# A change to a kernel

A Trainium2 kernel in raw Bass. Each change is traced through the code before it is run; then its result is given, and at the end why.

## The inputs

From the reference program:

~~~python
kernel_name = 'mk_flamingo_gated_d1_seqx_r4_ee90e2'
~~~

The reference program's inputs, by name, type and shape:

~~~text
x: float32 [4, 1024, 256]
ctx_1024: float32 [4, 77, 256]
mask_BxSxS2_ff0: float32 [4, 1024, 77]
g_xattn: float32 [1]
g_ffn: float32 [1]
L0_xattn_Wq: float32 [256, 256]
L0_xattn_Wk: float32 [256, 256]
L0_xattn_Wv: float32 [256, 256]
L0_ffn_P_w: float32 [64, 256]
L0_ffn_U1: float32 [12, 64]
L0_ffn_U2: float32 [12, 64]
L0_ffn_U3: float32 [12, 64]
L0_ffn_W1: float32 [12, 256, 256]
L0_ffn_W2: float32 [12, 256, 256]
L0_ffn_b2: float32 [12, 256]
~~~

## The kernel

This version passes the check below.

~~~python
from contextlib import ExitStack
import concourse.bass as bass
from concourse import mybir
F32 = mybir.dt.float32
F32R = mybir.dt.float32r
ALU = mybir.AluOpType
ACT = mybir.ActivationFunctionType
AX = mybir.AxisListType
LN_EPS = 1e-5
LOWEST = -3.4028234663852886e38
PICKED = 3.4028234663852886e38
def gated_xattn_and_routed_ffn(nc, x, ctx_t, mask, g_xattn, g_ffn, wq, wk_t, wv_t, p_w, u_t, w1_t, w2_t, b2, out):
    P = 128
    B, S, D = x.shape
    SC = mask.shape[2]
    L = b2.shape[0]
    KD = D // P
    TILES = B * S // P
    TPB = S // P
    R = 3
    TOPK = 3
    ZW = L + 8 - TOPK
    PAIRS = L // 2
    RING = 4
    ADDR = p_w.shape[0]
    CHUNK = 1024
    WCH = L * D // CHUNK
    NCH = KD * WCH
    STAGES = 4
    SCALE = 1.0 / float(D) ** 0.5
    BN = nc.vector.BN_STATS_DIM
    assert D == KD * P == 256 and L % 2 == 0 and 2 * D == 512 and CHUNK % D == 0 and S % P == 0
    x_rows = x.rearrange("b (n p) d -> p (b n) d", p=P)
    out_rows = out.rearrange("b (n p) d -> p (b n) d", p=P)
    mask_rows = mask.rearrange("b (n p) s -> p (b n) s", p=P)
    with ExitStack() as ctx:
        def sb(name, shape, dt=F32):
            return ctx.enter_context(nc.sbuf_tensor(name, shape, dt))
        def ps(name, shape):
            return ctx.enter_context(nc.psum_tensor(name, shape, F32))
        def sem(name):
            return ctx.enter_context(nc.semaphore(name))
        ring = ps("ring", [P, RING, 2 * D])
        turn_ps = ps("turn_ps", [P, 2 * D])
        hturn_ps = ps("hturn_ps", [P, 2 * D])
        att_ps = ps("att_ps", [P, 2 * D])
        bias_ps = ps("bias_ps", [P, 2 * D])
        xb = sb("xb", [P, TILES, D])
        maskb = sb("maskb", [P, TILES, SC])
        ident = sb("ident", [P, P])
        minus_half = sb("minus_half", [P, 1])
        eps = sb("eps", [P, 1])
        ctxb = sb("ctxb", [P, KD, B * SC])
        wqb = sb("wqb", [P, KD, D])
        wkb = sb("wkb", [P, KD, D])
        wvb = sb("wvb", [P, KD, D])
        pwb = sb("pwb", [ADDR, D])
        utb = sb("utb", [ADDR, R * L])
        b2b = sb("b2b", [L, D])
        gates = sb("gates", [P, 2])
        tg = sb("tg", [P, 2])
        b2g = sb("b2g", [L, D])
        kt = sb("kt", [P, KD, B * SC])
        qk = sb("qk", [P, KD, B * SC])
        vb = sb("vb", [SC, B, D])
        pu_hi = sb("pu_hi", [P, KD, R * L], F32R)
        pu_lo = sb("pu_lo", [P, KD, R * L], F32R)
        wstage = [sb(f"wstage{n}", [P, CHUNK]) for n in range(STAGES)]
        w1_hi = sb("w1_hi", [P, KD, L * D], F32R)
        w1_lo = sb("w1_lo", [P, KD, L * D], F32R)
        w2_hi = sb("w2_hi", [P, KD, L * D], F32R)
        w2_lo = sb("w2_lo", [P, KD, L * D], F32R)
        stats1 = sb("stats1", [P, BN])
        mv1 = sb("mv1", [P, 2])
        var1 = sb("var1", [P, 1])
        rstd1 = sb("rstd1", [P, 1])
        xn1 = sb("xn1", [P, D])
        xn1_t = sb("xn1_t", [P, KD, P])
        scores = sb("scores", [P, SC])
        neg_max = sb("neg_max", [P, 1])
        probs = sb("probs", [P, SC])
        row_sum = sb("row_sum", [P, 1])
        inv_sum = sb("inv_sum", [P, 1])
        probs_t = sb("probs_t", [SC, P])
        stats2 = sb("stats2", [P, BN])
        mv2 = sb("mv2", [P, 2])
        var2 = sb("var2", [P, 1])
        rstd2 = sb("rstd2", [P, 1])
        xn2 = sb("xn2", [P, D])
        x2_hi = sb("x2_hi", [P, KD, P], F32R)
        x2_lo = sb("x2_lo", [P, KD, P], F32R)
        z = sb("z", [P, R, ZW])
        top = sb("top", [P, R, 8])
        wanted = sb("wanted", [P, R, 8])
        marked = sb("marked", [P, R, ZW])
        zs = sb("zs", [P, R, L])
        ez = sb("ez", [P, R, L])
        picked = sb("picked", [P, R, L])
        zsum = sb("zsum", [P, R])
        zinv = sb("zinv", [P, R])
        comb = sb("comb", [P, R, L])
        comb_old = sb("comb_old", [P, R - 1, L])
        acc1 = sb("acc1", [P, 2, D])
        hsum = sb("hsum", [P, D])
        hid = sb("hid", [P, D])
        h_hi = sb("h_hi", [P, KD, P], F32R)
        h_lo = sb("h_lo", [P, KD, P], F32R)
        c3_t = sb("c3_t", [L, P])
        acc2 = sb("acc2", [P, 2, D])
        outb = sb("outb", [P, 1, D])
        small_in = sem("small_in")
        x_first = sem("x_first")
        x_rest = sem("x_rest")
        mask_in = sem("mask_in")
        chunk_in = [sem(f"chunk_in{n}") for n in range(STAGES)]
        ident_ready = sem("ident_ready")
        fills_ready = sem("fills_ready")
        tg_ready = sem("tg_ready")
        prep_mm = sem("prep_mm")
        kt_ready = sem("kt_ready")
        qk_ready = sem("qk_ready")
        vb_ready = sem("vb_ready")
        b2g_ready = sem("b2g_ready")
        pu_hi_ready = sem("pu_hi_ready")
        pu_lo_ready = sem("pu_lo_ready")
        w_hi_ready = sem("w_hi_ready")
        w_lo_ready = sem("w_lo_ready")
        t1_done = sem("t1_done")
        scores_done = sem("scores_done")
        pt_done = sem("pt_done")
        pv_done = sem("pv_done")
        t2_done = sem("t2_done")
        z_done = sem("z_done")
        m1_done = sem("m1_done")
        ht_done = sem("ht_done")
        c3t_done = sem("c3t_done")
        bias_done = sem("bias_done")
        m2_done = sem("m2_done")
        xn1t_ready = sem("xn1t_ready")
        probs_ready = sem("probs_ready")
        probst_ready = sem("probst_ready")
        x2hi_ready = sem("x2hi_ready")
        ez_ready = sem("ez_ready")
        hid_ready = sem("hid_ready")
        hhi_ready = sem("hhi_ready")
        c3t_ready = sem("c3t_ready")
        parts1_ready = sem("parts1_ready")
        stats1_ready = sem("stats1_ready")
        xn1_ready = sem("xn1_ready")
        scores_ready = sem("scores_ready")
        inv_ready = sem("inv_ready")
        x1_ready = sem("x1_ready")
        parts2_ready = sem("parts2_ready")
        stats2_ready = sem("stats2_ready")
        xn2_ready = sem("xn2_ready")
        x2lo_ready = sem("x2lo_ready")
        z_read = sem("z_read")
        top_ready = sem("top_ready")
        zs_ready = sem("zs_ready")
        wanted_ready = sem("wanted_ready")
        marked_ready = sem("marked_ready")
        weigh_ready = sem("weigh_ready")
        comb_ready = sem("comb_ready")
        comb_old_ready = sem("comb_old_ready")
        c1_done = sem("c1_done")
        hsum_ready = sem("hsum_ready")
        hlo_ready = sem("hlo_ready")
        start2_ready = sem("start2_ready")
        c2_done = sem("c2_done")
        out_ready = sem("out_ready")
        rstd1_ready = sem("rstd1_ready")
        rstd2_ready = sem("rstd2_ready")
        out_stored = sem("out_stored")
        SMALL = 9
        FIRST = 4
        REST = (TILES - FIRST) // 4
        block = ctx.enter_context(nc.Block())
        def split_chunks():
            for w in range(2):
                for c in range(WCH):
                    for k in range(KD):
                        yield w, (w * WCH + c) * KD + k, k, slice(c * CHUNK, (c + 1) * CHUNK)
        BEFORE = [(-1, True, False, False), (0, True, True, False), (1, True, True, True)]
        AFTER = [(TILES - 1, False, True, True), (TILES, False, False, True)]
        LOOP = (2, TILES - 1)
        @block.sync
        def _(sp):
            sp.dma_start(xb[:, 0:FIRST, :], x_rows[:, 0:FIRST, :]).then_inc(x_first, 16)
            sp.dma_start(ctxb[:, :, :], ctx_t.rearrange("(k p) s -> p k s", p=P)).then_inc(small_in, 16)
            sp.dma_start(wkb[:, :, :], wk_t.rearrange("(k p) h -> p k h", p=P)).then_inc(small_in, 16)
            sp.dma_start(wqb[:, :, :], wq.rearrange("(k p) h -> p k h", p=P)).then_inc(small_in, 16)
            sp.dma_start(wvb[:, :, :], wv_t.rearrange("(k p) h -> p k h", p=P)).then_inc(small_in, 16)
            sp.dma_start(pwb[:, :], p_w).then_inc(small_in, 16)
            sp.dma_start(utb[:, :], u_t).then_inc(small_in, 16)
            sp.dma_start(b2b[:, :], b2).then_inc(small_in, 16)
            sp.dma_start(gates[:, 0:1], g_xattn.rearrange("(a n) -> a n", a=1).to_broadcast([P, 1])).then_inc(small_in, 16)
            sp.dma_start(gates[:, 1:2], g_ffn.rearrange("(a n) -> a n", a=1).to_broadcast([P, 1])).then_inc(small_in, 16)
            sp.dma_start(maskb[:, :, :], mask_rows).then_inc(mask_in, 16)
            for w, n, k, cols in split_chunks():
                if n >= STAGES:
                    sp.wait_ge(w_lo_ready, n - STAGES + 1)
                src = (w1_t, w2_t)[w][k * P:(k + 1) * P, cols]
                sp.dma_start(wstage[n % STAGES][:, :], src).then_inc(chunk_in[n % STAGES], 16)
            for n in range(4):
                part = slice(FIRST + n * REST, FIRST + (n + 1) * REST)
                sp.dma_start(xb[:, part, :], x_rows[:, part, :]).then_inc(x_rest, 16)
            def store(o):
                sp.wait_ge(out_ready, o + 1)
                sp.dma_start(out_rows[:, bass.ds(o, 1), :], outb[:, :, :]).then_inc(out_stored, 16)
            store(0)
            with sp.Fori(1, TILES) as o:
                store(o)
            sp.wait_ge(out_stored, 16 * TILES)
        @block.gpsimd
        def _(pool):
            nc.gpsimd.memset(minus_half[:, :], -0.5).then_inc(fills_ready, 1)
            nc.gpsimd.memset(eps[:, :], LN_EPS).then_inc(fills_ready, 1)
            nc.gpsimd.memset(z[:, :, :], LOWEST).then_inc(fills_ready, 1)
            nc.gpsimd.memset(wanted[:, :, :], LOWEST).then_inc(fills_ready, 1)
            nc.gpsimd.memset(ident[:, :], 0.0).then_inc(fills_ready, 1)
            pool.wait_ge(fills_ready, 5)
            nc.gpsimd.affine_select(out=ident[:, :], in_=ident[:, :], compare_op=ALU.not_equal, fill=1.0,
                                    base=0, pattern=[[-1, P]], channel_multiplier=1).then_inc(ident_ready, 1)
            def rstd(n, stats_ready, mv, var, rs, ready):
                pool.wait_ge(stats_ready, n + 1)
                nc.gpsimd.tensor_tensor(var[:, :], mv[:, 1:2], eps[:, :], ALU.add).then_inc(ready, 1)
                pool.wait_ge(ready, 2 * n + 1)
                nc.gpsimd.tensor_tensor(rs[:, :], var[:, :], minus_half[:, :], ALU.pow).then_inc(ready, 1)
            def both(n):
                rstd(n, stats1_ready, mv1, var1, rstd1, rstd1_ready)
                rstd(n, stats2_ready, mv2, var2, rstd2, rstd2_ready)
            both(0)
            with pool.Fori(1, TILES) as n:
                both(n)
        @block.scalar
        def _(act):
            act.wait_ge(small_in, 16 * SMALL)
            nc.scalar.activation(tg[:, :], gates[:, :], ACT.Tanh).then_inc(tg_ready, 1)
            act.wait_ge(prep_mm, 1)
            for m in range(KD):
                nc.scalar.activation(kt[:, m, :], ring[:, m, 0:B * SC], ACT.Copy).then_inc(kt_ready, 1)
            act.wait_ge(tg_ready, 1)
            act.wait_ge(prep_mm, 2)
            for b in range(B):
                src = ring[0:SC, 2 + b // 2, (b % 2) * D:(b % 2 + 1) * D]
                nc.scalar.activation(vb[:, b, :], src, ACT.Copy, scale=tg[0:SC, 0:1]).then_inc(vb_ready, 1)
            nc.scalar.activation(b2g[:, :], b2b[:, :], ACT.Copy, scale=tg[0:L, 1:2]).then_inc(b2g_ready, 1)
            act.wait_ge(prep_mm, 3)
            nc.scalar.activation(pu_hi[:, :, :], bias_ps[:, 0:KD * R * L].rearrange("p (k n) -> p k n", k=KD),
                                 ACT.Copy).then_inc(pu_hi_ready, 1)
            act.wait_ge(prep_mm, 4)
            for m in range(KD):
                src = (att_ps, hturn_ps)[m][:, 0:B * SC]
                nc.scalar.activation(qk[:, m, :], src, ACT.Copy, scale=SCALE).then_inc(qk_ready, 1)
            def split_high(weight):
                for w, n, k, cols in split_chunks():
                    if w == weight:
                        act.wait_ge(chunk_in[n % STAGES], 16 * (n // STAGES + 1))
                        dst = (w1_hi, w2_hi)[w][:, k, cols]
                        gate = 1.0 if w == 0 else tg[:, 1:2]
                        nc.scalar.activation(dst, wstage[n % STAGES][:, :], ACT.Copy, scale=gate).then_inc(w_hi_ready, 1)
            def step(i, attend, first, second):
                n, o = i + 1, i - 1
                if second:
                    act.wait_ge(ht_done, o + 1)
                    nc.scalar.activation(h_hi[:, :, :], hturn_ps[:, 0:D].rearrange("p (k t) -> p k t", k=KD),
                                         ACT.Copy).then_inc(hhi_ready, 1)
                if attend:
                    act.wait_ge(t1_done, n + 1)
                    nc.scalar.activation(xn1_t[:, :, :], turn_ps[:, 0:D].rearrange("p (k t) -> p k t", k=KD),
                                         ACT.Copy).then_inc(xn1t_ready, 1)
                if second:
                    act.wait_ge(c3t_done, o + 1)
                    nc.scalar.activation(c3_t[:, :], bias_ps[0:L, 0:P], ACT.Copy).then_inc(c3t_ready, 1)
                if attend:
                    act.wait_ge(scores_ready, 2 * n + 2)
                    nc.scalar.activation(probs[:, :], scores[:, :], ACT.Exp, bias=neg_max[:, 0:1],
                                         accum_out=row_sum[:, 0:1]).then_inc(probs_ready, 1)
                    act.wait_ge(pt_done, n + 1)
                    nc.scalar.activation(probs_t[:, :], turn_ps[0:SC, 0:P], ACT.Copy).then_inc(probst_ready, 1)
                if first:
                    act.wait_ge(hsum_ready, i + 1)
                    nc.scalar.activation(hid[:, :], hsum[:, :], ACT.Gelu).then_inc(hid_ready, 1)
                if attend:
                    act.wait_ge(t2_done, n + 1)
                    nc.scalar.activation(x2_hi[:, :, :], turn_ps[:, 0:D].rearrange("p (k t) -> p k t", k=KD),
                                         ACT.Copy).then_inc(x2hi_ready, 1)
                    act.wait_ge(zs_ready, n + 1)
                    nc.scalar.activation(ez[:, :, :], zs[:, :, :], ACT.Exp).then_inc(ez_ready, 1)
            step(*BEFORE[0])
            split_high(0)
            step(*BEFORE[1])
            split_high(1)
            step(*BEFORE[2])
            with act.Fori(*LOOP) as i:
                step(i, True, True, True)
            for args in AFTER:
                step(*args)
        @block.vector
        def _(dve):
            dve.wait_ge(pu_hi_ready, 1)
            nc.vector.tensor_tensor(pu_lo[:, :, :], bias_ps[:, 0:KD * R * L].rearrange("p (k n) -> p k n", k=KD),
                                    pu_hi[:, :, :].bitcast(F32), ALU.subtract).then_inc(pu_lo_ready, 1)
            def split_low(weight):
                for w, n, k, cols in split_chunks():
                    if w == weight:
                        dve.wait_ge(w_hi_ready, n + 1)
                        src = wstage[n % STAGES][:, :]
                        hi = (w1_hi, w2_hi)[w][:, k, cols].bitcast(F32)
                        lo = (w1_lo, w2_lo)[w][:, k, cols]
                        if w == 0:
                            nc.vector.tensor_tensor(lo, src, hi, ALU.subtract).then_inc(w_lo_ready, 1)
                        else:
                            nc.vector.scalar_tensor_tensor(lo, src, tg[:, 1:2], hi, ALU.mult,
                                                           ALU.subtract).then_inc(w_lo_ready, 1)
            def normalise(n, src, mv, rs, dst, rstd_ready, ready):
                dve.wait_ge(rstd_ready, 2 * n + 2)
                nc.vector.tensor_scalar(dst[:, :], src, mv[:, 0:1], rs[:, 0:1], ALU.subtract,
                                        ALU.mult).then_inc(ready, 1)
            def combine1(i, pair, halves=(0, 1)):
                if 0 in halves:
                    dve.wait_ge(m1_done, PAIRS * i + pair + 1)
                for e in (2 * pair + h for h in halves):
                    half = e % 2
                    product = ring[:, pair % RING, half * D:(half + 1) * D]
                    weight = comb[:, 0, e:e + 1]
                    if pair == 0:
                        ins = nc.vector.tensor_scalar(acc1[:, half, :], product, weight, None, ALU.mult)
                    else:
                        dve.wait_ge(c1_done, L * i + e - 1)
                        ins = nc.vector.scalar_tensor_tensor(acc1[:, half, :], product, weight, acc1[:, half, :],
                                                             ALU.mult, ALU.add)
                    ins.then_inc(c1_done, 1)
            def combine2(o, pair, halves=(0, 1)):
                if 0 in halves:
                    dve.wait_ge(m2_done, PAIRS * o + pair + 1)
                for e in (2 * pair + h for h in halves):
                    half = e % 2
                    product = ring[:, (PAIRS + pair) % RING, half * D:(half + 1) * D]
                    weight = comb_old[:, 0, e:e + 1]
                    if e == 1:
                        ins = nc.vector.tensor_scalar(acc2[:, half, :], product, weight, None, ALU.mult)
                    else:
                        if e == 0:
                            dve.wait_ge(start2_ready, o + 1)
                        else:
                            dve.wait_ge(c2_done, L * o + e - 1)
                        ins = nc.vector.scalar_tensor_tensor(acc2[:, half, :], product, weight, acc2[:, half, :],
                                                             ALU.mult, ALU.add)
                    ins.then_inc(c2_done, 1)
            def xtile(t):
                return xb[:, bass.ds(t, 1), :].rearrange("p a d -> p (a d)")
            def step(i, attend, first, second):
                n, o = i + 1, i - 1
                if attend:
                    nc.vector.bn_stats(stats1[:, :], xtile(n)).then_inc(parts1_ready, 1)
                    dve.wait_ge(parts1_ready, n + 1)
                if first:
                    dve.wait_ge(comb_ready, i + 1)
                    combine1(i, 0, (0,))
                if attend:
                    nc.vector.bn_aggr(mv1[:, :], stats1[:, :]).then_inc(stats1_ready, 1)
                if first:
                    combine1(i, 0, (1,))
                if attend:
                    normalise(n, xtile(n), mv1, rstd1, xn1, rstd1_ready, xn1_ready)
                if first:
                    combine1(i, 1)
                if second:
                    dve.wait_ge(hhi_ready, o + 1)
                    nc.vector.tensor_tensor(h_lo[:, :, :], hturn_ps[:, 0:D].rearrange("p (k t) -> p k t", k=KD),
                                            h_hi[:, :, :].bitcast(F32), ALU.subtract).then_inc(hlo_ready, 1)
                if first:
                    combine1(i, 2)
                if attend:
                    dve.wait_ge(scores_done, n + 1)
                    nc.vector.tensor_tensor(scores[:, :], att_ps[:, 0:SC],
                                            maskb[:, bass.ds(n, 1), :].rearrange("p a s -> p (a s)"),
                                            ALU.add).then_inc(scores_ready, 1)
                    dve.wait_ge(scores_ready, 2 * n + 1)
                    nc.vector.tensor_reduce(neg_max[:, 0:1], scores[:, :], AX.X, ALU.max,
                                            negate=True).then_inc(scores_ready, 1)
                if first:
                    combine1(i, 3)
                if second:
                    dve.wait_ge(bias_done, o + 1)
                    nc.vector.tensor_tensor(acc2[:, 0, :], bias_ps[:, D:2 * D], xtile(o),
                                            ALU.add).then_inc(start2_ready, 1)
                if first:
                    combine1(i, 4)
                if attend:
                    dve.wait_ge(probs_ready, n + 1)
                    nc.vector.reciprocal(inv_sum[:, 0:1], row_sum[:, 0:1]).then_inc(inv_ready, 1)
                if first:
                    combine1(i, 5)
                    dve.wait_ge(c1_done, L * (i + 1))
                    nc.vector.tensor_tensor(hsum[:, :], acc1[:, 0, :], acc1[:, 1, :],
                                            ALU.add).then_inc(hsum_ready, 1)
                if attend:
                    dve.wait_ge(inv_ready, n + 1)
                    dve.wait_ge(pv_done, n + 1)
                    nc.vector.scalar_tensor_tensor(xtile(n), att_ps[:, D:2 * D], inv_sum[:, 0:1], xtile(n),
                                                   ALU.mult, ALU.add).then_inc(x1_ready, 1)
                    dve.wait_ge(x_first, 16)
                    dve.wait_ge(x1_ready, n + 1)
                    nc.vector.bn_stats(stats2[:, :], xtile(n)).then_inc(parts2_ready, 1)
                    dve.wait_ge(parts2_ready, n + 1)
                if second:
                    combine2(o, 0, (0,))
                if attend:
                    nc.vector.bn_aggr(mv2[:, :], stats2[:, :]).then_inc(stats2_ready, 1)
                if second:
                    combine2(o, 0, (1,))
                if attend:
                    normalise(n, xtile(n), mv2, rstd2, xn2, rstd2_ready, xn2_ready)
                if second:
                    combine2(o, 1)
                    combine2(o, 2)
                if attend:
                    dve.wait_ge(x2hi_ready, n + 1)
                    nc.vector.tensor_tensor(x2_lo[:, :, :], turn_ps[:, 0:D].rearrange("p (k t) -> p k t", k=KD),
                                            x2_hi[:, :, :].bitcast(F32), ALU.subtract).then_inc(x2lo_ready, 1)
                if second:
                    combine2(o, 3)
                if attend:
                    dve.wait_ge(z_done, n + 1)
                    nc.vector.tensor_copy(z[:, :, 0:L], att_ps[:, 128:128 + R * L].rearrange("p (r e) -> p r e", r=R)
                                          ).then_inc(z_read, 1)
                    dve.wait_ge(fills_ready, 5)
                    dve.wait_ge(z_read, n + 1)
                    for r in range(R):
                        nc.vector.max(top[:, r, :], z[:, r, 0:L]).then_inc(top_ready, 1)
                    dve.wait_ge(top_ready, R * (n + 1))
                    nc.vector.tensor_tensor(zs[:, :, :], z[:, :, 0:L], top[:, :, 0:1].to_broadcast([P, R, L]),
                                            ALU.subtract).then_inc(zs_ready, 1)
                    nc.vector.tensor_copy(wanted[:, :, 0:TOPK], top[:, :, 0:TOPK]).then_inc(wanted_ready, 1)
                if second:
                    combine2(o, 4)
                if attend:
                    dve.wait_ge(fills_ready, 5)
                    dve.wait_ge(wanted_ready, n + 1)
                    for r in range(R):
                        nc.vector.match_replace(marked[:, r, :], wanted[:, r, :], z[:, r, :],
                                                PICKED).then_inc(marked_ready, 1)
                if second:
                    combine2(o, 5)
                    dve.wait_ge(c2_done, L * (o + 1))
                    if not (type(o) is int and o == 0):
                        dve.wait_ge(out_stored, 16 * o)
                    nc.vector.tensor_tensor(outb[:, 0, :], acc2[:, 0, :], acc2[:, 1, :],
                                            ALU.add).then_inc(out_ready, 1)
                if first:
                    nc.vector.tensor_copy(comb_old[:, :, :], comb[:, 1:R, :]).then_inc(comb_old_ready, 1)
                if attend:
                    dve.wait_ge(marked_ready, R * (n + 1))
                    dve.wait_ge(ez_ready, n + 1)
                    nc.vector.scalar_tensor_tensor(picked[:, :, :], marked[:, :, 0:L], PICKED, ez[:, :, :],
                                                   ALU.is_equal, ALU.mult).then_inc(weigh_ready, 1)
                    dve.wait_ge(weigh_ready, 3 * n + 1)
                    nc.vector.tensor_reduce(zsum[:, :], picked[:, :, :], AX.X, ALU.add).then_inc(weigh_ready, 1)
                    dve.wait_ge(weigh_ready, 3 * n + 2)
                    nc.vector.reciprocal(zinv[:, :], zsum[:, :]).then_inc(weigh_ready, 1)
                    dve.wait_ge(weigh_ready, 3 * n + 3)
                    nc.vector.tensor_tensor(comb[:, :, :], picked[:, :, :],
                                            zinv[:, :].rearrange("p (r a) -> p r a", a=1).to_broadcast([P, R, L]),
                                            ALU.mult).then_inc(comb_ready, 1)
            dve.wait_ge(x_first, 16)
            dve.wait_ge(mask_in, 16)
            dve.wait_ge(fills_ready, 5)
            step(*BEFORE[0])
            split_low(0)
            step(*BEFORE[1])
            split_low(1)
            dve.wait_ge(x_rest, 64)
            step(*BEFORE[2])
            with dve.Fori(*LOOP) as i:
                step(i, True, True, True)
            for args in AFTER:
                step(*args)
        @block.tensor
        def _(pe):
            pe.wait_ge(small_in, 16 * SMALL)
            for m in range(KD):
                for k in range(KD):
                    mm = nc.tensor.matmul(ring[:, m, 0:B * SC], wkb[:, k, m * P:(m + 1) * P], ctxb[:, k, :],
                                          start=k == 0, stop=k == KD - 1)
            mm.then_inc(prep_mm, 1)
            for b in range(B):
                for k in range(KD):
                    mm = nc.tensor.matmul(ring[0:SC, 2 + b // 2, (b % 2) * D:(b % 2 + 1) * D],
                                          ctxb[:, k, b * SC:(b + 1) * SC], wvb[:, k, :],
                                          start=k == 0, stop=k == KD - 1)
            mm.then_inc(prep_mm, 1)
            for m in range(KD):
                mm = nc.tensor.matmul(bias_ps[:, m * R * L:(m + 1) * R * L], pwb[:, m * P:(m + 1) * P], utb[:, :],
                                      start=True, stop=True)
            mm.then_inc(prep_mm, 1)
            pe.wait_ge(kt_ready, KD)
            for m in range(KD):
                for k in range(KD):
                    mm = nc.tensor.matmul((att_ps, hturn_ps)[m][:, 0:B * SC], wqb[:, k, m * P:(m + 1) * P],
                                          kt[:, k, :], start=k == 0, stop=k == KD - 1)
            mm.then_inc(prep_mm, 1)
            pe.wait_ge(ident_ready, 1)
            pe.wait_ge(qk_ready, KD)
            pe.wait_ge(vb_ready, B)
            pe.wait_ge(b2g_ready, 1)
            pe.wait_ge(pu_lo_ready, 1)
            def turn(dst, src):
                return nc.tensor.transpose(dst, src, ident[0:src.shape[0], 0:src.shape[0]])
            def three_passes(dst, a_hi, a_lo, w_hi, w_lo, cols):
                for k in range(KD):
                    nc.tensor.matmul(dst, a_hi[:, k, :], w_hi[:, k, cols], start=k == 0, stop=False)
                    nc.tensor.matmul(dst, a_hi[:, k, :], w_lo[:, k, cols], start=False, stop=False)
                    mm = nc.tensor.matmul(dst, a_lo[:, k, :], w_hi[:, k, cols], start=False, stop=k == KD - 1)
                return mm
            def mixture1(i, pair, beside_second, settle):
                if pair >= RING:
                    pe.wait_ge(c1_done, L * i + 2 * (pair - RING) + 2)
                elif beside_second:
                    pe.wait_ge(c2_done, L * (i - 2) + 2 * (pair + 2) + 2)
                elif settle:
                    pe.wait_ge(c1_done, L * i)
                three_passes(ring[:, pair % RING, :], x2_hi, x2_lo, w1_hi, w1_lo,
                             slice(2 * pair * D, 2 * (pair + 1) * D)).then_inc(m1_done, 1)
            def mixture2(o, pair, beside_first):
                if pair >= RING:
                    pe.wait_ge(c2_done, L * o + 2 * (pair - RING) + 2)
                elif beside_first:
                    pe.wait_ge(c1_done, L * (o + 1) + 2 * (pair + 2) + 2)
                else:
                    pe.wait_ge(c2_done, L * o)
                three_passes(ring[:, (PAIRS + pair) % RING, :], h_hi, h_lo, w2_hi, w2_lo,
                             slice(2 * pair * D, 2 * (pair + 1) * D)).then_inc(m2_done, 1)
            def step(i, attend, first, second):
                n, o = i + 1, i - 1
                after_first = not (type(i) is int and i < 2)
                def m1(pair):
                    if first:
                        mixture1(i, pair, after_first, type(i) is int and i == 1)
                def m2(pair):
                    if second:
                        mixture2(o, pair, first)
                m1(0)
                if second:
                    pe.wait_ge(hid_ready, o + 1)
                    for k in range(KD):
                        mm = turn(hturn_ps[:, k * P:(k + 1) * P], hid[:, k * P:(k + 1) * P])
                    mm.then_inc(ht_done, 1)
                m1(1)
                if attend:
                    pe.wait_ge(xn1_ready, n + 1)
                    for k in range(KD):
                        mm = turn(turn_ps[:, k * P:(k + 1) * P], xn1[:, k * P:(k + 1) * P])
                    mm.then_inc(t1_done, 1)
                if second:
                    pe.wait_ge(comb_old_ready, o + 1)
                    turn(bias_ps[0:L, 0:P], comb_old[:, 1, :]).then_inc(c3t_done, 1)
                m1(2)
                if attend:
                    pe.wait_ge(xn1t_ready, n + 1)
                    if not (type(n) is int and n == 0):
                        pe.wait_ge(z_read, n)
                    for k in range(KD):
                        mm = nc.tensor.matmul(att_ps[:, 0:SC], xn1_t[:, k, :],
                                              qk[:, k, bass.ds((n // TPB) * SC, SC)],
                                              start=k == 0, stop=k == KD - 1)
                    mm.then_inc(scores_done, 1)
                m1(3)
                if second:
                    pe.wait_ge(c3t_ready, o + 1)
                    nc.tensor.matmul(bias_ps[:, D:2 * D], c3_t[:, :], b2g[:, :], start=True,
                                     stop=True).then_inc(bias_done, 1)
                m1(4)
                if attend:
                    pe.wait_ge(probs_ready, n + 1)
                    turn(turn_ps[0:SC, 0:P], probs[:, :]).then_inc(pt_done, 1)
                m1(5)
                if attend:
                    pe.wait_ge(probst_ready, n + 1)
                    nc.tensor.matmul(att_ps[:, D:2 * D], probs_t[:, :],
                                     vb[:, bass.ds(n // TPB, 1), :].rearrange("s a d -> s (a d)"),
                                     start=True, stop=True).then_inc(pv_done, 1)
                if second:
                    pe.wait_ge(hlo_ready, o + 1)
                m2(0)
                m2(1)
                m2(2)
                if attend:
                    pe.wait_ge(xn2_ready, n + 1)
                    for k in range(KD):
                        mm = turn(turn_ps[:, k * P:(k + 1) * P], xn2[:, k * P:(k + 1) * P])
                    mm.then_inc(t2_done, 1)
                m2(3)
                m2(4)
                if attend:
                    pe.wait_ge(x2lo_ready, n + 1)
                    three_passes(att_ps[:, 128:128 + R * L], x2_hi, x2_lo, pu_hi, pu_lo,
                                 slice(0, R * L)).then_inc(z_done, 1)
                m2(5)
            step(*BEFORE[0])
            pe.wait_ge(w_lo_ready, NCH)
            step(*BEFORE[1])
            pe.wait_ge(w_lo_ready, 2 * NCH)
            step(*BEFORE[2])
            with pe.Fori(*LOOP) as i:
                step(i, True, True, True)
            for args in AFTER:
                step(*args)
def kernel(**inputs):
    import numpy as np
    import concourse.bacc as bacc
    from concourse.bass_utils import run_bass_kernel_spmd
    def turned(a):
        return np.ascontiguousarray(np.asarray(a).T)
    ctx = np.asarray(inputs["ctx_1024"])
    w1, w2 = np.asarray(inputs["L0_ffn_W1"]), np.asarray(inputs["L0_ffn_W2"])
    u = np.concatenate([np.asarray(inputs[f"L0_ffn_U{n}"]) for n in (1, 2, 3)], axis=0)
    arrays = {
        "x": np.ascontiguousarray(inputs["x"]),
        "ctx_t": turned(ctx.reshape(-1, ctx.shape[2])),
        "mask": np.ascontiguousarray(inputs["mask_BxSxS2_ff0"]),
        "g_xattn": np.ascontiguousarray(inputs["g_xattn"]),
        "g_ffn": np.ascontiguousarray(inputs["g_ffn"]),
        "wq": np.ascontiguousarray(inputs["L0_xattn_Wq"]),
        "wk_t": turned(inputs["L0_xattn_Wk"]),
        "wv_t": turned(inputs["L0_xattn_Wv"]),
        "p_w": np.ascontiguousarray(inputs["L0_ffn_P_w"]),
        "u_t": turned(u),
        "w1_t": turned(w1.reshape(-1, w1.shape[2])),
        "w2_t": turned(w2.reshape(-1, w2.shape[2])),
        "b2": np.ascontiguousarray(inputs["L0_ffn_b2"]),
    }
    nc = bacc.Bacc("TRN2", target_bir_lowering=False, num_devices=1)
    feeds, args = {}, []
    for name, a in arrays.items():
        feeds[f"in_{name}"] = a
        args.append(nc.dram_tensor(f"in_{name}", a.shape, mybir.dt.from_np(a.dtype), kind="ExternalInput").ap())
    out = nc.dram_tensor("out", arrays["x"].shape, F32, kind="ExternalOutput").ap()
    gated_xattn_and_routed_ffn(nc, *args, out)
    result = run_bass_kernel_spmd(nc, [feeds], core_ids=[0])
    return result.results[0]["out"]
~~~

## The check

Each version is built for the chip and then run in the instruction-level simulator with its race detector on. The run must end, and the outputs must be finite and agree with the reference within bounds. A version can fail by a data race, a semaphore race, a deadlock, NaN or inf, wrong values, a read of memory that it has not written, or a refusal by the build. The simulator fills memory that was never written with NaN and refuses most reads of bytes that still belong to an earlier tile.

## Change 1, to the kernel above

~~~diff
--- before.py
+++ after.py
@@ -180,9 +180,11 @@
                 for c in range(WCH):
                     for k in range(KD):
                         yield w, (w * WCH + c) * KD + k, k, slice(c * CHUNK, (c + 1) * CHUNK)
-        BEFORE = [(-1, True, False, False), (0, True, True, False), (1, True, True, True)]
-        AFTER = [(TILES - 1, False, True, True), (TILES, False, False, True)]
-        LOOP = (2, TILES - 1)
+        BEFORE = [(-2, True, False, False, False), (-1, True, True, False, False),
+                  (0, True, True, True, False), (1, True, True, True, True)]
+        AFTER = [(TILES - 2, False, True, True, True), (TILES - 1, False, False, True, True),
+                 (TILES, False, False, False, True)]
+        LOOP = (2, TILES - 2)
         @block.sync
         def _(sp):
             sp.dma_start(xb[:, 0:FIRST, :], x_rows[:, 0:FIRST, :]).then_inc(x_first, 16)
@@ -259,7 +261,7 @@
                         dst = (w1_hi, w2_hi)[w][:, k, cols]
                         gate = 1.0 if w == 0 else tg[:, 1:2]
                         nc.scalar.activation(dst, wstage[n % STAGES][:, :], ACT.Copy, scale=gate).then_inc(w_hi_ready, 1)
-            def step(i, attend, first, second):
+            def step(i, norm, attend, first, second):
                 n, o = i + 1, i - 1
                 if second:
                     act.wait_ge(ht_done, o + 1)
@@ -288,12 +290,13 @@
                     act.wait_ge(zs_ready, n + 1)
                     nc.scalar.activation(ez[:, :, :], zs[:, :, :], ACT.Exp).then_inc(ez_ready, 1)
             step(*BEFORE[0])
+            step(*BEFORE[1])
             split_high(0)
-            step(*BEFORE[1])
+            step(*BEFORE[2])
             split_high(1)
-            step(*BEFORE[2])
+            step(*BEFORE[3])
             with act.Fori(*LOOP) as i:
-                step(i, True, True, True)
+                step(i, True, True, True, True)
             for args in AFTER:
                 step(*args)
         @block.vector
@@ -313,10 +316,6 @@
                         else:
                             nc.vector.scalar_tensor_tensor(lo, src, tg[:, 1:2], hi, ALU.mult,
                                                            ALU.subtract).then_inc(w_lo_ready, 1)
-            def normalise(n, src, mv, rs, dst, rstd_ready, ready):
-                dve.wait_ge(rstd_ready, 2 * n + 2)
-                nc.vector.tensor_scalar(dst[:, :], src, mv[:, 0:1], rs[:, 0:1], ALU.subtract,
-                                        ALU.mult).then_inc(ready, 1)
             def combine1(i, pair, halves=(0, 1)):
                 if 0 in halves:
                     dve.wait_ge(m1_done, PAIRS * i + pair + 1)
@@ -350,116 +349,128 @@
                     ins.then_inc(c2_done, 1)
             def xtile(t):
                 return xb[:, bass.ds(t, 1), :].rearrange("p a d -> p (a d)")
-            def step(i, attend, first, second):
-                n, o = i + 1, i - 1
-                if attend:
-                    nc.vector.bn_stats(stats1[:, :], xtile(n)).then_inc(parts1_ready, 1)
-                    dve.wait_ge(parts1_ready, n + 1)
+            def step(i, norm, attend, first, second):
+                m, n, o = i + 2, i + 1, i - 1
+                def one(*halves):
+                    if first:
+                        combine1(i, *halves)
+                def two(*halves):
+                    if second:
+                        combine2(o, *halves)
                 if first:
                     dve.wait_ge(comb_ready, i + 1)
-                    combine1(i, 0, (0,))
-                if attend:
-                    nc.vector.bn_aggr(mv1[:, :], stats1[:, :]).then_inc(stats1_ready, 1)
-                if first:
-                    combine1(i, 0, (1,))
-                if attend:
-                    normalise(n, xtile(n), mv1, rstd1, xn1, rstd1_ready, xn1_ready)
-                if first:
-                    combine1(i, 1)
+                one(0)
                 if second:
                     dve.wait_ge(hhi_ready, o + 1)
                     nc.vector.tensor_tensor(h_lo[:, :, :], hturn_ps[:, 0:D].rearrange("p (k t) -> p k t", k=KD),
                                             h_hi[:, :, :].bitcast(F32), ALU.subtract).then_inc(hlo_ready, 1)
-                if first:
-                    combine1(i, 2)
+                one(1)
                 if attend:
                     dve.wait_ge(scores_done, n + 1)
                     nc.vector.tensor_tensor(scores[:, :], att_ps[:, 0:SC],
                                             maskb[:, bass.ds(n, 1), :].rearrange("p a s -> p (a s)"),
                                             ALU.add).then_inc(scores_ready, 1)
+                one(2, (0,))
+                if attend:
                     dve.wait_ge(scores_ready, 2 * n + 1)
                     nc.vector.tensor_reduce(neg_max[:, 0:1], scores[:, :], AX.X, ALU.max,
                                             negate=True).then_inc(scores_ready, 1)
-                if first:
-                    combine1(i, 3)
+                one(2, (1,))
+                if norm:
+                    nc.vector.bn_stats(stats1[:, :], xtile(m)).then_inc(parts1_ready, 1)
+                    dve.wait_ge(parts1_ready, m + 1)
+                one(3, (0,))
+                if norm:
+                    nc.vector.bn_aggr(mv1[:, :], stats1[:, :]).then_inc(stats1_ready, 1)
+                one(3, (1,))
+                if attend:
+                    dve.wait_ge(probs_ready, n + 1)
+                    nc.vector.reciprocal(inv_sum[:, 0:1], row_sum[:, 0:1]).then_inc(inv_ready, 1)
                 if second:
                     dve.wait_ge(bias_done, o + 1)
                     nc.vector.tensor_tensor(acc2[:, 0, :], bias_ps[:, D:2 * D], xtile(o),
                                             ALU.add).then_inc(start2_ready, 1)
-                if first:
-                    combine1(i, 4)
-                if attend:
-                    dve.wait_ge(probs_ready, n + 1)
-                    nc.vector.reciprocal(inv_sum[:, 0:1], row_sum[:, 0:1]).then_inc(inv_ready, 1)
-                if first:
-                    combine1(i, 5)
-                    dve.wait_ge(c1_done, L * (i + 1))
-                    nc.vector.tensor_tensor(hsum[:, :], acc1[:, 0, :], acc1[:, 1, :],
-                                            ALU.add).then_inc(hsum_ready, 1)
+                one(4)
+                if norm:
+                    dve.wait_ge(rstd1_ready, 2 * m + 2)
+                    nc.vector.tensor_scalar(xn1[:, :], xtile(m), mv1[:, 0:1], rstd1[:, 0:1], ALU.subtract,
+                                            ALU.mult).then_inc(xn1_ready, 1)
                 if attend:
                     dve.wait_ge(inv_ready, n + 1)
                     dve.wait_ge(pv_done, n + 1)
                     nc.vector.scalar_tensor_tensor(xtile(n), att_ps[:, D:2 * D], inv_sum[:, 0:1], xtile(n),
                                                    ALU.mult, ALU.add).then_inc(x1_ready, 1)
-                    dve.wait_ge(x_first, 16)
                     dve.wait_ge(x1_ready, n + 1)
+                one(5, (0,))
+                if attend:
                     nc.vector.bn_stats(stats2[:, :], xtile(n)).then_inc(parts2_ready, 1)
                     dve.wait_ge(parts2_ready, n + 1)
-                if second:
-                    combine2(o, 0, (0,))
+                one(5, (1,))
                 if attend:
                     nc.vector.bn_aggr(mv2[:, :], stats2[:, :]).then_inc(stats2_ready, 1)
-                if second:
-                    combine2(o, 0, (1,))
-                if attend:
-                    normalise(n, xtile(n), mv2, rstd2, xn2, rstd2_ready, xn2_ready)
-                if second:
-                    combine2(o, 1)
-                    combine2(o, 2)
+                if first:
+                    dve.wait_ge(c1_done, L * (i + 1))
+                    nc.vector.tensor_tensor(hsum[:, :], acc1[:, 0, :], acc1[:, 1, :],
+                                            ALU.add).then_inc(hsum_ready, 1)
+                two(0, (0,))
+                if attend:
+                    dve.wait_ge(rstd2_ready, 2 * n + 2)
+                    nc.vector.tensor_scalar(xn2[:, :], xtile(n), mv2[:, 0:1], rstd2[:, 0:1], ALU.subtract,
+                                            ALU.mult).then_inc(xn2_ready, 1)
+                two(0, (1,))
+                two(1)
+                two(2, (0,))
                 if attend:
                     dve.wait_ge(x2hi_ready, n + 1)
                     nc.vector.tensor_tensor(x2_lo[:, :, :], turn_ps[:, 0:D].rearrange("p (k t) -> p k t", k=KD),
                                             x2_hi[:, :, :].bitcast(F32), ALU.subtract).then_inc(x2lo_ready, 1)
-                if second:
-                    combine2(o, 3)
+                two(2, (1,))
+                two(3, (0,))
                 if attend:
                     dve.wait_ge(z_done, n + 1)
                     nc.vector.tensor_copy(z[:, :, 0:L], att_ps[:, 128:128 + R * L].rearrange("p (r e) -> p r e", r=R)
                                           ).then_inc(z_read, 1)
+                two(3, (1,))
+                if attend:
                     dve.wait_ge(fills_ready, 5)
                     dve.wait_ge(z_read, n + 1)
                     for r in range(R):
                         nc.vector.max(top[:, r, :], z[:, r, 0:L]).then_inc(top_ready, 1)
+                two(4, (0,))
+                if attend:
                     dve.wait_ge(top_ready, R * (n + 1))
                     nc.vector.tensor_tensor(zs[:, :, :], z[:, :, 0:L], top[:, :, 0:1].to_broadcast([P, R, L]),
                                             ALU.subtract).then_inc(zs_ready, 1)
                     nc.vector.tensor_copy(wanted[:, :, 0:TOPK], top[:, :, 0:TOPK]).then_inc(wanted_ready, 1)
-                if second:
-                    combine2(o, 4)
+                two(4, (1,))
                 if attend:
                     dve.wait_ge(fills_ready, 5)
                     dve.wait_ge(wanted_ready, n + 1)
                     for r in range(R):
                         nc.vector.match_replace(marked[:, r, :], wanted[:, r, :], z[:, r, :],
                                                 PICKED).then_inc(marked_ready, 1)
-                if second:
-                    combine2(o, 5)
+                two(5, (0,))
+                if attend:
+                    dve.wait_ge(marked_ready, R * (n + 1))
+                    dve.wait_ge(ez_ready, n + 1)
+                    nc.vector.scalar_tensor_tensor(picked[:, :, :], marked[:, :, 0:L], PICKED, ez[:, :, :],
+                                                   ALU.is_equal, ALU.mult).then_inc(weigh_ready, 1)
+                two(5, (1,))
+                if attend:
+                    dve.wait_ge(weigh_ready, 3 * n + 1)
+                    nc.vector.tensor_reduce(zsum[:, :], picked[:, :, :], AX.X, ALU.add).then_inc(weigh_ready, 1)
+                if second:
                     dve.wait_ge(c2_done, L * (o + 1))
                     if not (type(o) is int and o == 0):
                         dve.wait_ge(out_stored, 16 * o)
                     nc.vector.tensor_tensor(outb[:, 0, :], acc2[:, 0, :], acc2[:, 1, :],
                                             ALU.add).then_inc(out_ready, 1)
+                if attend:
+                    dve.wait_ge(weigh_ready, 3 * n + 2)
+                    nc.vector.reciprocal(zinv[:, :], zsum[:, :]).then_inc(weigh_ready, 1)
                 if first:
                     nc.vector.tensor_copy(comb_old[:, :, :], comb[:, 1:R, :]).then_inc(comb_old_ready, 1)
                 if attend:
-                    dve.wait_ge(marked_ready, R * (n + 1))
-                    dve.wait_ge(ez_ready, n + 1)
-                    nc.vector.scalar_tensor_tensor(picked[:, :, :], marked[:, :, 0:L], PICKED, ez[:, :, :],
-                                                   ALU.is_equal, ALU.mult).then_inc(weigh_ready, 1)
-                    dve.wait_ge(weigh_ready, 3 * n + 1)
-                    nc.vector.tensor_reduce(zsum[:, :], picked[:, :, :], AX.X, ALU.add).then_inc(weigh_ready, 1)
-                    dve.wait_ge(weigh_ready, 3 * n + 2)
-                    nc.vector.reciprocal(zinv[:, :], zsum[:, :]).then_inc(weigh_ready, 1)
                     dve.wait_ge(weigh_ready, 3 * n + 3)
                     nc.vector.tensor_tensor(comb[:, :, :], picked[:, :, :],
                                             zinv[:, :].rearrange("p (r a) -> p r a", a=1).to_broadcast([P, R, L]),
@@ -468,13 +479,14 @@
             dve.wait_ge(mask_in, 16)
             dve.wait_ge(fills_ready, 5)
             step(*BEFORE[0])
+            step(*BEFORE[1])
             split_low(0)
-            step(*BEFORE[1])
+            step(*BEFORE[2])
             split_low(1)
             dve.wait_ge(x_rest, 64)
-            step(*BEFORE[2])
+            step(*BEFORE[3])
             with dve.Fori(*LOOP) as i:
-                step(i, True, True, True)
+                step(i, True, True, True, True)
             for args in AFTER:
                 step(*args)
         @block.tensor
@@ -532,7 +544,7 @@
                     pe.wait_ge(c2_done, L * o)
                 three_passes(ring[:, (PAIRS + pair) % RING, :], h_hi, h_lo, w2_hi, w2_lo,
                              slice(2 * pair * D, 2 * (pair + 1) * D)).then_inc(m2_done, 1)
-            def step(i, attend, first, second):
+            def step(i, norm, attend, first, second):
                 n, o = i + 1, i - 1
                 after_first = not (type(i) is int and i < 2)
                 def m1(pair):
@@ -547,7 +559,6 @@
                     for k in range(KD):
                         mm = turn(hturn_ps[:, k * P:(k + 1) * P], hid[:, k * P:(k + 1) * P])
                     mm.then_inc(ht_done, 1)
-                m1(1)
                 if attend:
                     pe.wait_ge(xn1_ready, n + 1)
                     for k in range(KD):
@@ -556,7 +567,7 @@
                 if second:
                     pe.wait_ge(comb_old_ready, o + 1)
                     turn(bias_ps[0:L, 0:P], comb_old[:, 1, :]).then_inc(c3t_done, 1)
-                m1(2)
+                m1(1)
                 if attend:
                     pe.wait_ge(xn1t_ready, n + 1)
                     if not (type(n) is int and n == 0):
@@ -566,45 +577,46 @@
                                               qk[:, k, bass.ds((n // TPB) * SC, SC)],
                                               start=k == 0, stop=k == KD - 1)
                     mm.then_inc(scores_done, 1)
+                m1(2)
                 m1(3)
+                if attend:
+                    pe.wait_ge(probs_ready, n + 1)
+                    turn(turn_ps[0:SC, 0:P], probs[:, :]).then_inc(pt_done, 1)
                 if second:
                     pe.wait_ge(c3t_ready, o + 1)
                     nc.tensor.matmul(bias_ps[:, D:2 * D], c3_t[:, :], b2g[:, :], start=True,
                                      stop=True).then_inc(bias_done, 1)
                 m1(4)
                 if attend:
-                    pe.wait_ge(probs_ready, n + 1)
-                    turn(turn_ps[0:SC, 0:P], probs[:, :]).then_inc(pt_done, 1)
-                m1(5)
-                if attend:
                     pe.wait_ge(probst_ready, n + 1)
                     nc.tensor.matmul(att_ps[:, D:2 * D], probs_t[:, :],
                                      vb[:, bass.ds(n // TPB, 1), :].rearrange("s a d -> s (a d)"),
                                      start=True, stop=True).then_inc(pv_done, 1)
+                m1(5)
                 if second:
                     pe.wait_ge(hlo_ready, o + 1)
                 m2(0)
                 m2(1)
-                m2(2)
                 if attend:
                     pe.wait_ge(xn2_ready, n + 1)
                     for k in range(KD):
                         mm = turn(turn_ps[:, k * P:(k + 1) * P], xn2[:, k * P:(k + 1) * P])
                     mm.then_inc(t2_done, 1)
+                m2(2)
                 m2(3)
-                m2(4)
                 if attend:
                     pe.wait_ge(x2lo_ready, n + 1)
                     three_passes(att_ps[:, 128:128 + R * L], x2_hi, x2_lo, pu_hi, pu_lo,
                                  slice(0, R * L)).then_inc(z_done, 1)
+                m2(4)
                 m2(5)
-            step(*BEFORE[0])
+            step(*BEFORE[1])
             pe.wait_ge(w_lo_ready, NCH)
-            step(*BEFORE[1])
+            step(*BEFORE[2])
             pe.wait_ge(w_lo_ready, 2 * NCH)
-            step(*BEFORE[2])
+            step(*BEFORE[3])
             with pe.Fori(*LOOP) as i:
-                step(i, True, True, True)
+                step(i, True, True, True, True)
             for args in AFTER:
                 step(*args)
 def kernel(**inputs):
~~~

### Trace

1. The hunks in order.
 - `BEFORE`, `AFTER`, `LOOP`: a fourth flag `norm`, one more leading step (i = -2), one more trailing step, and the loop ends at TILES - 2.
 - ACT: `step` takes `norm`; there is one more step before `split_high(0)`.
 - DVE: the helper `normalise` is removed and written inline twice. stats1/mv1/xn1 now serve tile m = i + 2. The combines are interleaved in new places, and `dve.wait_ge(x_first, 16)` inside the step is gone. hsum, the z chain, picked/zsum/zinv and comb_old are reordered.
 - DVE driver: four leading steps.
 - PE: `step` takes `norm`; `m1(...)` and `m2(...)` move around the turns. PE skips `BEFORE[0]`.
 - The pool block, with `rstd` and `both`, and the sync block have no hunk.

2. Tile coverage. norm runs at i = -2, -1, 0, 1 (m = 0, 1, 2, 3) and in the loop at i = 2 .. TILES-3 (m = 4 .. TILES-1). attend runs from i = -1 (n = 0) to i = TILES-2 (n = TILES-1). first runs from i = 0 to TILES-1. second runs from i = 1 (o = 0) to TILES (o = TILES-1). Each stage covers every tile once, so the counts agree at both ends.

3. Are the x tiles present before they are read? m = 0, 1, 2 are read before `dve.wait_ge(x_rest, 64)`, and all lie in `xb[:, 0:FIRST, :]` with FIRST = 4, behind the initial `dve.wait_ge(x_first, 16)`. m = 3 comes after the x_rest wait and m = 4 is the first tile of the rest. The removed inner x_first wait repeated that initial one. Nothing is lost.

4. DVE step i = -2, m = 0. No combine runs. `bn_stats(stats1)` raises parts1_ready to 1 and the wait for m + 1 = 1 is met. `bn_aggr(mv1)` raises stats1_ready to 1. Next comes `dve.wait_ge(rstd1_ready, 2 * m + 2)`, that is 2. Pool in `both(0)` calls `rstd(0, stats1_ready, ...)`: it waits for stats1_ready >= 1, increments to 1, waits for 1, and runs pow to reach 2. DVE passes and writes xn1, so xn1_ready = 1.

5. Pool goes on at once to the second call of `both(0)`: `rstd(n, stats2_ready, mv2, var2, rstd2, rstd2_ready)`, whose first line is `pool.wait_ge(stats_ready, n + 1)`, here stats2_ready >= 1. Pool issues its own stream in order, so the `both(1)` waits and adds stand behind this one.

6. DVE step i = -1, m = 1, n = 0, first part. first and second are false, so `one` and `two` do nothing. The first attend line is `dve.wait_ge(scores_done, n + 1)`, that is 1. PE begins with `step(*BEFORE[1])`, waits for xn1_ready >= 1 (met in step 4), and turns xn1, so t1_done = 1. ACT in `step(*BEFORE[1])` waits for t1_done >= 1 and copies xn1_t. PE waits for xn1t_ready >= 1, skips z_read because n is the int 0, and raises scores_done to 1. DVE adds the mask and reduces, so scores_ready goes to 1 and then 2.

7. Same step, norm part. bn_stats for m = 1 raises parts1_ready to 2 and the wait for 2 is met. bn_aggr rewrites mv1. Is the old mv1 still being read by Pool? DVE had waited for rstd1_ready >= 2, which follows Pool's add of mv1 and its pow, so the Pool read is closed. stats1_ready = 2. ACT has seen scores_ready >= 2 and run Exp, so probs_ready = 1; DVE passes `dve.wait_ge(probs_ready, n + 1)` and computes inv_sum.

8. Next on DVE is the inline normalise for m = 1: `dve.wait_ge(rstd1_ready, 2 * m + 2)`, that is rstd1_ready >= 4. Who can raise it past 2? Only `rstd(1, stats1_ready, ...)` on Pool, the first call of `both(1)`. By step 5 Pool stands at stats2_ready >= 1.

9. Who raises stats2_ready? The only increment is `nc.vector.bn_aggr(mv2[:, :], stats2[:, :]).then_inc(stats2_ready, 1)` on DVE. For n = 0 its first occurrence is in this same step i = -1, after the x1 update and the bn_stats of stats2, and thus behind the wait for rstd1_ready >= 4 in DVE's stream. Step i = -2 has attend False and does not issue it. So DVE waits for Pool's rstd1 of tile 1, and Pool waits for DVE's stats2 of tile 0. The cycle is closed.

10. Can another engine break it? rstd1_ready is passed as `ready` only by Pool's first `rstd` call, with two increments per tile. stats2_ready has the one writer. Neither is touched by SP, ACT or PE. In the earlier ordering tile n's stats1, rstd1, stats2 and rstd2 followed each other on DVE within one step, which matched Pool's `both(n)`. The new ordering asks for stats1/rstd1 of tile n + 1 before stats2 of tile n, and Pool's program order does not follow.

11. The others at that point. PE sets pt_done and, once ACT has copied probs_t, pv_done = 1, then stops at xn2_ready >= 1, which DVE never sets. ACT stops at t2_done >= 1, before `split_high(0)`. SP issues the first four weight chunks and stops at w_lo_ready >= 1. Every stream is stuck.

12. Could a race be met before the stall? turn_ps is overwritten by the probs turn after xn1t_ready, so ACT's read is over. The pv matmul writes att_ps in the bank that DVE read for scores. It follows probst_ready, hence probs_ready, hence scores_ready >= 2, which is after that read. The Trainium skill's PSUM page warns that two engines in one bank and quadrant collide; here the chain through semaphores keeps them apart. xn1 is not rewritten, because its second write is behind the blocked wait. The stats1, parts1 and scores waits each have a single incrementing engine with exact counts.

13. Build matters. No new buffer, dtype or operand kind appears, and the inline tensor_scalar has the operands of the removed helper. The moved matmuls keep their shapes. The moved combines in later steps, comb_old and the ring order are never reached.

14. Weighing. The cycle of steps 8 and 9 occurs in the second DVE step, on every schedule, before any first or second stage work. No earlier race, unwritten read or build fault was found. The forecast is a hang, with DVE at rstd1_ready >= 4 and Pool at stats2_ready >= 1.

Verdict before the run: it deadlocks (chance of passing: 2 in 100).

### Result

The version deadlocked.

~~~text
DeadlockException: Deadlock detected!
simulate(): machine quiescent with 55 timeline(s) still parked — deadlock:
  core 0 I-1057: parked on SemWait { wait: SyncWait { sync_type: semaphore, id: 147, ant_name: Some("xn2_ready"), wait_mode: sem_ge_imm, wait_value: Some(1), wait_reg: None }, receive_overhead_ns: 29 }
  core 0 I-1077: parked on Device
~~~

## Trying a fix

Steps 5, 8 and 9 found this fault. The message shows PE's transpose parked on `xn2_ready` >= 1, as step 11 foresaw; it does not name the Pool and DVE waits. Pool's program must serve rstd1 of tile n + 1 before rstd2 of tile n, with its end tiles handled outside the pairs.

~~~diff
--- before.py
+++ after.py
@@ -230,9 +230,11 @@
                 nc.gpsimd.tensor_tensor(rs[:, :], var[:, :], minus_half[:, :], ALU.pow).then_inc(ready, 1)
             def both(n):
-                rstd(n, stats1_ready, mv1, var1, rstd1, rstd1_ready)
+                rstd(n + 1, stats1_ready, mv1, var1, rstd1, rstd1_ready)
                 rstd(n, stats2_ready, mv2, var2, rstd2, rstd2_ready)
+            rstd(0, stats1_ready, mv1, var1, rstd1, rstd1_ready)
             both(0)
-            with pool.Fori(1, TILES) as n:
+            with pool.Fori(1, TILES - 1) as n:
                 both(n)
+            rstd(TILES - 1, stats2_ready, mv2, var2, rstd2, rstd2_ready)
         @block.scalar
         def _(act):
~~~

Pool now runs rstd1 of tile 0, then rstd1(n + 1) and rstd2(n) for n = 0 to TILES - 2, then rstd2(TILES - 1). This is DVE's order, with each tile served once. The risk lies in later steps that the hang hid: moved combines, ring slots and the early write of xn1. The latter follows `scores_done`, hence the transpose, and the ring waits match the new order, so a pass is likely. Chance of passing: 90 in 100.

The patched version failed with a data race.

~~~text
RaceCondition: Single-core race (core 0)
WRITE(comb) without proper synchronization with prior op READ(comb) which is DVE instruction #71, but this WRITE is only synchronized with DVE instructions through #70.
Prior Instruction I-442 : DVE TensorCopy out=[dt.float32@comb_old_set:[[24, 128], [1, 24]]] in=[dt.float32@comb_set+12:[[36, 128], [1, 24]]]  update:S[comb_old_ready]++1
Current Instruction I-444 : DVE TensorTensor wait:S[weigh_ready]>=6 out=[dt.float32@comb_set:[[36, 128], [1, 36]]] in=[dt.float32@picked_set:[[36, 128], [1, 36]], dt.float32@zinv_set:[[3, 128], [1, 3], [0, 12]]] op=AluOpType.mult  update:S[comb_ready]++1
~~~

### A second try, on top of the first

The first fault is gone: the run went past the Pool cycle to step i = 0, and a race it hid now shows. Prior op I-442, DVE #71, is the `comb_old` copy reading `comb`; current op I-444 writes `comb` after weigh_ready >= 6, that is 3n + 3 for n = 1. The sixth increment comes from the `zinv` reciprocal, DVE #70, issued before the copy, so the wait cannot cover the read at #71. Program order alone does not suffice. The change set this off by moving the copy behind the reciprocal. The repair must complete the copy before the write. Putting it just ahead of the reciprocal lets the existing wait for weigh_ready cover it; no other overwrite on DVE shows this slip.

~~~diff
--- before.py
+++ after.py
@@ -468,10 +468,9 @@
                     nc.vector.tensor_tensor(outb[:, 0, :], acc2[:, 0, :], acc2[:, 1, :],
                                             ALU.add).then_inc(out_ready, 1)
+                if first:
+                    nc.vector.tensor_copy(comb_old[:, :, :], comb[:, 1:R, :]).then_inc(comb_old_ready, 1)
                 if attend:
                     dve.wait_ge(weigh_ready, 3 * n + 2)
                     nc.vector.reciprocal(zinv[:, :], zsum[:, :]).then_inc(weigh_ready, 1)
-                if first:
-                    nc.vector.tensor_copy(comb_old[:, :, :], comb[:, 1:R, :]).then_inc(comb_old_ready, 1)
-                if attend:
                     dve.wait_ge(weigh_ready, 3 * n + 3)
                     nc.vector.tensor_tensor(comb[:, :, :], picked[:, :, :],
~~~

The wait for 3n + 3 now reaches an instruction behind the copy, which closes the race. The copy still follows the `c2_done` wait, so the old `comb_old` reads are over. The opening `comb_ready` wait covers reuse of stats1, mv1, acc1, acc2, z, top and picked; step i = TILES is covered through `bias_done` and `comb_old_ready`. Another hidden race in the moved stages is the remaining risk, judged small. Chance of passing: 91 in 100.

The patched version passed the check.

The run confirms that Pool's stream and DVE's order fit together and that the `comb` race is gone; the patched version was not run on a chip. Both hunks cure their faults and keep the early norm. The copy gives up its later place, so the reciprocal now queues behind it. "The opening `comb_ready` wait covers reuse of stats1, mv1" is false at i = -1, where `first` is False: `rstd1_ready` >= 2 and `scores_done` >= 1 cover it.

## Why change 1 failed

The rule comes from the code: each stream meets its waits in program order, and no increment behind a blocked wait can release it. Before the change DVE asked for the norms in the order of `both(n)`. The Trainium skill's page on debugging hangs lists unsatisfiable semaphore waits as a cause, so a chip would hang too (not run).

The race follows a second rule, the race detector's: a wait on the increment of an engine's compute instruction covers that engine's compute up to the incrementing instruction, and nothing later. Before the change the `comb_old` copy stood ahead of `picked`, `zsum` and `zinv`, so the wait for 3n + 3 covered it.

The trace in hindsight. Steps 8 and 9 decided the hang, and step 11 placed PE at its `xn2_ready` wait. Step 13 left the moved combines, `comb_old` and the ring order of later steps unexamined as never reached. A second fault lay there: the `comb_old` copy had moved behind the `zinv` reciprocal, and it showed once the hang was gone. The patched version passes with the other moved lines as the change left them, which settles them for the simulator alone.

To carry over. When a change pipelines one stage a tile ahead on one engine, write out the wait and increment order of every engine serving that stage, including blocks without a hunk. Check the first trips for a helper stream that still takes the stages in the old order. Then, for each moved read, check that some wait before the next overwrite still covers, directly or through other engines' waits, an instruction of the reading engine at or behind that read.
